# A change to a kernel

A Trainium2 kernel in raw Bass for eight cores. Each change is traced through the code before it is run; then its result is given, and at the end why.

## The inputs

From the reference program:

~~~python
kernel_name = 'mk_adj_resnorm_d2_adj_256_c4acf1'
~~~

The reference program's inputs, by name, type and shape, before any split over the cores:

~~~text
x: float32 [128, 128, 256]
adj: float32 [128, 128, 128]
L0_gnn_w_se: float32 [3, 256]
L0_gnn_b_se: float32 [3]
L0_gnn_conv1_w: float32 [256, 256, 1]
L0_gnn_bn1_g: float32 [256]
L0_gnn_bn1_b: float32 [256]
L0_gnn_bn1_m: float32 [256]
L0_gnn_bn1_v: float32 [256]
L0_gnn_conv2_w: float32 [256, 256, 17]
L0_gnn_bn2_g: float32 [256]
L0_gnn_bn2_b: float32 [256]
L0_gnn_bn2_m: float32 [256]
L0_gnn_bn2_v: float32 [256]
L0_gnn_w_msg: float32 [256, 256]
L0_gnn_b_msg: float32 [256]
L0_gnn_w_ih: float32 [768, 512]
L0_gnn_b_ih: float32 [768]
L0_gnn_w_hh: float32 [768, 256]
L0_gnn_b_hh: float32 [768]
L1_gnn_weight: float32 [256, 256]
L1_gnn_bias: float32 [256]
~~~

## The kernel

This version passes the check below. Parts that the changes do not touch are left out, as marked.

~~~python
# ... lines 1 to 3 stand in the diff
F32 = mybir.dt.float32
F32R = mybir.dt.float32r
ALU = mybir.AluOpType
ACT = mybir.ActivationFunctionType
CORES = 8
BATCH = 128
P = 128
KT = 2
D = KT * P
GB = 4
COLS = GB * P
BATCHES = BATCH // CORES
GROUPS = BATCHES // GB
PAIRS = BATCHES // 2
# ... lines 18 to 20 left out
OUTS = 16
NODE_WINDOWS = P // OUTS
WINDOW = OUTS + TAPS - 1
FREQS = WINDOW // 2
FREQ_ROWS = 2 * FREQS
ROWS = P
WINDOWS = NODE_WINDOWS * FREQ_ROWS // ROWS
OPACK = P // TAPS
OGROUPS = -(-D // OPACK)
OPAD = OGROUPS * OPACK + 1
OSTEP = -(-OGROUPS // PAIRS)
TAP_BANKS = 3
OFIRST = 2
Y_BUFFERS = 3
WEIGHTS_FREE, ROWS_FREE, FIRST_FREE = 6, 8, 12
SE = 3
SE_ROWS = 2 * 32 + SE
# ... lines 38 to 43 left out
W_OUT = D + SE_COLS
WARM_UP = 10
def wait(engine, semaphore, count):
    if not isinstance(count, int) or count > 0:
        engine.wait_ge(semaphore, count)
def rounded_parts(engine, chain, high, low, value):
    sem, n = chain
    engine.tensor_copy(high, value).then_inc(sem, 1)
    engine.wait_ge(sem, n + 1)
    engine.tensor_tensor(low, value, high.bitcast(F32), ALU.subtract).then_inc(sem, 1)
    return sem, n + 2
class Memory:
    START = 16512
    FREQ_BYTES = 2 * OPAD * 4
    BLOCK = FREQS * FREQ_BYTES
# ... lines 59 to 64 stand in the diff
        self.nc = nc
        self.free = [list(span) for span in free]
    def __call__(self, name, shape, dt=F32):
        size = 4
        for n in shape[1:]:
            size *= n
        for span in self.free:
            if span[0] + size <= span[1]:
                offset = span[0]
                span[0] += -(-size // 32) * 32
                return self.nc.alloc_sbuf_tensor_at(name, shape, dt, offset=offset)
        raise ValueError(f"no room for {name}: {size} of {self.free}")
def layer_tensors(nc):
# ... lines 78 to 93 left out
    for front, plan in zip(fronts, plans):
        end = front
        for free, tensors in plan.items():
            memory = Memory(nc, [(end, front + free * Memory.FREQ_BYTES)])
# ... lines 98 to 100 left out
        rest.append((end, front + Memory.BLOCK))
    t["s_nodes"] = Memory(nc, [(Memory.KEPT, Memory.END)])("s_nodes", [P, BATCHES, SE_COLS])
    vectors = Memory(nc, [(Memory.VECTORS, Memory.KEPT)])
    for name, shape in (("ident", [P, P]), ("se_mask", [P, SE_HALF]), ("bmsg", [P, D]), ("bl1", [P, D]), ("bn2", [P, 4, KT]),
                        ("bg_raw", [P, 8, KT]), ("bg", [P, 4, KT])):
        t[name] = vectors(name, shape)
    work = Memory(nc, [(Memory.WORK, Memory.VECTORS)])
    for name, shape in (("w_msg_raw", [P, KT, D]), ("w_hh_raw", [P, KT, 3 * D]), ("w_ih_raw", [P, 2 * KT, 3 * D]),
                        ("inv_raw", [ROWS, WINDOWS, P]), ("mean_matrix", [P, P])):
        t[name] = work(name, shape)
    t["w_1_raw"] = t["w_msg_raw"]
# ... lines 112 to 147 stand in the diff
        s_w_in = sem("conv1_loaded")
        s_se_in = sem("se_bias_loaded")
        s_dft = sem("row_dft_loaded")
        s_tdft = sem("tap_dft_loaded")
# ... lines 152 to 162 left out
        s_hh = sem("h_high")
        s_hl = sem("h_low")
        s_f = sem("spectrum_done")
        s_s = sem("spectrum_copied")
# ... lines 167 to 181 stand in the diff
                cols = slice((q % 2) * 2 * P, (q % 2 + 1) * 2 * P)
                sp.dma_start(x[q % 2][:], xT[q // 2][:, :, cols].rearrange("k p c -> p k c")).then_inc(s_x[q % 2], 16)
            def load_taps(q, first=0):
                if q >= 2:
                    sp.wait_ge(s_tm, groups(q - 2)[-1] + 1)
                sp.dma_start(taps_in[q % 2][:, first:len(groups(q))], taps[:, groups(q)[first]:groups(q)[-1] + 1]).then_inc(s_taps[q % 2], 16)
            sp.dma_start(tdft[:], tap_dft).then_inc(s_tdft, 16)
            sp.dma_start(taps_in[0][:, 0:OFIRST], taps[:, 0:OFIRST]).then_inc(s_taps_first, 16)
            sp.dma_start(bn[:, 0:4], bn1).then_inc(s_bn_in, 16)
            sp.dma_start(ident[:], identity).then_inc(s_ident, 16)
            sp.dma_start(w_raw[:, :, 0:D], conv1_wT).then_inc(s_w_in, 16)
            sp.wait_ge(s_pool, 5)
            sp.dma_start(w_raw[:, :, D:D + SE], w_seT.rearrange("(k p) m -> p k m", p=P)[:, :, 0:SE]).then_inc(s_w_in, 16)
            for row in (0, 32):
                sp.dma_start(se_raw[row:row + 1, 0:SE], se_bias[0:SE].rearrange("s o -> o s")).then_inc(s_se_in, 16)
            load_taps(0, OFIRST)
            load_x(0)
            sp.dma_start(dft_raw[:], row_dft).then_inc(s_dft, 16)
            load_x(1)
            load_taps(1)
# ... lines 202 to 209 stand in the diff
            pool.memset(w_raw[:, :, D:W_OUT], 0.0).then_inc(s_pool, 1)
            pool.memset(se_raw[:], 0.0).then_inc(s_pool, 1)
            pool.wait_ge(s_pool, 5)
            pool.wait_ge(s_bn_in, 16)
            for n, (to, of, other, op) in enumerate(((3, 3, 4, ALU.add), (3, 3, 5, ALU.pow), (0, 0, 3, ALU.mult),
                                                     (2, 2, 0, ALU.mult), (1, 1, 2, ALU.subtract))):
                pool.tensor_tensor(bn[:, to], bn[:, of], bn[:, other], op).then_inc(s_bn, 1)
                pool.wait_ge(s_bn, n + 1)
# ... lines 218 to 225 stand in the diff
                    act.wait_ge(s_c, 2 * (q - 1))
                act.activation(xp[q % 2][0][:], x[q % 2][:], ACT.Copy).then_inc(s_xh, 1)
            def taps_high(of):
                for g in of:
                    act.wait_ge(s_tm, g + 1)
                    act.activation(weights_of(0, g), transformed(g), ACT.Copy).then_inc(s_th, 1)
            def h_high(q):
                for b in range(2 * q, 2 * q + 2):
                    act.wait_ge(s_c, b + 1)
                    if q >= 2:
                        act.wait_ge(s_f, KT * (q - 1))
                    act.activation(hp[q % 2][0][:, b % 2, :], c_banks[b % 3][:, 0:D], ACT.Relu).then_inc(s_hh, 1)
            taps_high(groups(0)[:OFIRST])
            x_high(0)
            taps_high(groups(0)[OFIRST:])
            x_high(1)
            h_high(0)
            for q in range(PAIRS):
                if q + 2 < PAIRS:
                    x_high(q + 2)
# ... lines 246 to 257 stand in the diff
                    dve.tensor_tensor(weights_of(1, g), transformed(g), weights_of(0, g).bitcast(F32), ALU.subtract).then_inc(s_tl, 1)
            dve.wait_ge(s_pool, 3)
            dve.memset(ones[:].bitcast(F32), 0.0).then_inc(s_w, 1)
            dve.wait_ge(s_w, 1)
            for row in (0, 32):
                dve.tensor_copy(ones[row:row + 1, :], all_ones[row:row + 1, :]).then_inc(s_w, 1)
            dve.wait_ge(s_ident, 16)
            dve.wait_ge(s_bn, 5)
            for n in range(2):
                for k in range(KT):
                    at = n * D + k * P
                    dve.tensor_scalar(diag[:, at:at + P], ident[:], bn[:, n, k:k + 1], None, ALU.mult).then_inc(s_diag, 1)
            taps_low(groups(0)[:OFIRST])
            dve.wait_ge(s_bc, 1)
            dve.tensor_copy(bias[:, 0:D], b_bank[:, D:2 * D]).then_inc(s_w, 1)
            dve.wait_ge(s_se_in, 32)
            dve.tensor_copy(bias[:, D:W_OUT], se_raw[:]).then_inc(s_w, 1)
            dve.wait_ge(s_w, 5)
            dve.tensor_tensor(bias[32:64, 0:D], b_bank[32:64, D:2 * D], bias[32:64, 0:D].bitcast(F32), ALU.subtract).then_inc(s_w, 1)
            dve.tensor_tensor(bias[32:64, D:W_OUT], se_raw[32:64, :], bias[32:64, D:W_OUT].bitcast(F32), ALU.subtract).then_inc(s_w, 1)
            dve.wait_ge(s_w_in, 32)
            for k in range(KT):
                dve.tensor_tensor(w_raw[:, k, 0:D], w_raw[:, k, 0:D], b_bank[:, 0:D], ALU.mult).then_inc(s_w, 1)
            dve.wait_ge(s_w, 7 + KT)
            chain = rounded_parts(dve, (s_w, 7 + KT), w[0][:], w[1][:], w_raw[:])
            assert chain[1] == CONV1_SPLIT
            dve.wait_ge(s_dft, 16)
            chain = rounded_parts(dve, chain, dft[0][:], dft[1][:], dft_raw[:])
            assert chain[1] == SETUP
            def h_low(q):
                for b in range(2 * q, 2 * q + 2):
                    dve.wait_ge(s_hh, b + 1)
                    dve.tensor_copy(s_nodes[:, b, :], c_banks[b % 3][:, D:W_OUT])
                    dve.scalar_tensor_tensor(hp[q % 2][1][:, b % 2, :], c_banks[b % 3][:, 0:D], 0.0,
                                             hp[q % 2][0][:, b % 2, :].bitcast(F32), ALU.max, ALU.subtract).then_inc(s_hl, 1)
            taps_low(groups(0)[OFIRST:])
            h_low(0)
# ... lines 295 to 302 stand in the diff
                for b in range(2):
                    wait(pe, s_hl, 2 * q + b - 2)
                    to = c_banks[(2 * q + b) % 3][:, 0:W_OUT]
                    n = 0
                    for l, r in ((0, 0), (0, 1), (1, 0)):
                        for k in range(KT):
                            nc.tensor.matmul(to, xp[i][l][:, k, b * P:(b + 1) * P], w[r][:, k, :], start=n == 0, stop=False)
                            n += 1
                    nc.tensor.matmul(to, ones[:], bias[:], start=False, stop=True).then_inc(s_c, 1)
            def taps_of(q, of):
                for g in of:
                    wait(pe, s_tl, g - TAP_BANKS + 1)
                    for k in range(KT):
                        rows = slice(k * FREQ_ROWS, (k + 1) * FREQ_ROWS)
                        mm = nc.tensor.matmul(transformed(g)[:, rows], taps_in[q % 2][:, g - groups(q)[0], k * P:(k + 1) * P],
                                              tdft[:], start=True, stop=True)
                    mm.then_inc(s_tm, 1)
            def dft_of(q):
                i = q % 2
                pe.wait_ge(s_hl, 2 * (q + 1))
                if q == 0:
                    pe.wait_ge(s_w, SETUP)
                for k in range(KT):
                    if q >= 1:
                        pe.wait_ge(s_s, KT * (q - 1) + k + 1)
# ... lines 328 to 331 left out
                    mm.then_inc(s_f, 1)
# ... lines 333 to 346 left out
            for q in range(PAIRS):
                if q + 1 < PAIRS:
                    conv1(q + 1)
# ... lines 350 to 357 stand in the diff
            return memory("gl_" + name, shape, dt)
        def sem(name):
            return ctx.enter_context(nc.semaphore("gl_" + name))
        def bank(name):
# ... lines 362 to 368 stand in the diff
        s_high, s_low, s_square = (work_space(f"s_{name}", [P, BATCHES, SE]) for name in ("high", "low", "square"))
        norm, norm_high, norm_low = (work_space(f"s_norm{part}", [P, BATCHES]) for part in ("", "_high", "_low"))
        w_msg, w_ih, w_hh, w_1, inv, msgp = ([ready[f"{name}_{part}"] for part in ("high", "low")]
                                             for name in ("w_msg", "w_ih", "w_hh", "w_1", "inv", "msg"))
        ident, bmsg, bl1, bn_raw, bg_raw, bg = (ready[name] for name in ("ident", "bmsg", "bl1", "bn2", "bg_raw", "bg"))
        s_nodes, se_mask, turned, spread = (ready[name] for name in ("s_nodes", "se_mask", "se_turned", "se_spread"))
        x = [ready[f"x_{i}"] for i in range(2)]
        xp = [[ready[f"x{i}_{part}"] for part in ("high", "low")] for i in range(2)]
        e, a, adj, a_parts = (ready[name] for name in ("e", "a", "adj", "a_parts"))
        ap = [a_parts[:, part] for part in range(2)]
        minus_half = sb("minus_half", [P, GB])
        eps = sb("eps", [P, GB])
        carrier = sb("wait_carrier", [P, 1])
        yf = [sb(f"spectra_in_{j}", [ROWS, 2 * WINDOWS, D]) for j in range(2)]
        yfp = pair("yf", [ROWS, 2 * WINDOWS, D])
        xc = sb("xc", [P, KT, COLS])
        xcp = [pair(f"xc{i}", [P, KT, COLS]) for i in range(2)]
        adj_o = sb("adj_o", [P, COLS])
        adjp = pair("adj", [P, COLS])
        nmpp = [pair(f"nmp{i}", [P, KT, COLS]) for i in range(2)]
# ... lines 389 to 391 left out
        hn = sb("hn", [P, COLS])
        u = sb("u", [P, KT, COLS])
        stats = sb("stats", [P, 3, GB, 6])
        moments = sb("moments", [P, 3, GB, 2])
        rstd = sb("rstd", [P, 3, GB])
        shift = sb("shift", [P, 2, GB])
        x2 = sb("x2", [P, GB, D])
        x2b = sb("x2b", [P, GB, D])
        up = pair("u", [P, KT, COLS])
        supp = pair("sup", [P, GB, D])
        y = sb("y", [P, GB, D])
# ... lines 403 to 408 stand in the diff
        mean_bank = work[4]
        nmp = [e, a]
        msg_sum = [e, a]
        def msg_banks(m):
            return (gate_banks[0], gate_banks[2]) if m == 1 else (work[0], work[1])
        def conv_banks(m):
            return (work[0], work[1]) if m else (work[3], work[4])
        def bank_r(g, k):
            return work[1] if (g, k) == (0, 1) else gate_banks[k]
        def bank_z(g, k):
            return work[0] if (g, k) == (0, 0) else gate_banks[2 * k]
# ... lines 420 to 442 left out
        def yf_parts(m, j):
            place = yfp if j == 0 else nmpp[m % 2 if m else 1]
            return [t[:] if j == 0 else t[:].rearrange("p k (b d) -> p (k b) d", d=D) for t in place]
        def nmp_sums(k, h):
# ... lines 447 to 452 stand in the diff
        s_mm = sem("products_done")
        s_b = sem("b_copied")
        s_y = sem("products_summed")
# ... lines 456 to 458 left out
        s_mean_matrix = sem("mean_matrix_set")
# ... lines 460 to 470 left out
        s_yf = [sem(f"spectra_loaded_{j}") for j in range(2)]
        s_adj = sem("adj_loaded")
        s_adjo = sem("adj_o_loaded")
        S = {}
# ... lines 475 to 483 left out
        block = ctx.enter_context(nc.Block())
# ... lines 485 to 493 left out
        def raw(piece):
            name, part = pieces[piece]
            return ready[name + "_raw"][:, part]
# ... lines 497 to 505 stand in the diff
        @block.sync
        def _(sp):
            def load_x(m):
                wait(sp, S["u_done"], KT * (m - 1))
                sp.dma_start(x[m % 2][:], xT[m].rearrange("k p c -> p k c")).then_inc(s_x[m % 2], 16)
            def load_adj(m):
                wait(sp, S["a"], m)
# ... lines 513 to 520 stand in the diff
            to = products_f.rearrange("b w f r o -> (b w) f r o")
            for f in range(FREQS):
                if f == ROWS_FREE:
                    sp.wait_ge(s_mm, ROWS_FREE)
                    load_x(0)
                if f == FIRST_FREE:
                    sp.wait_ge(s_mm, FIRST_FREE)
                    load_adj(0)
                    load_x(1)
                sp.wait_ge(s_y, 2 * (f + 1))
                sp.dma_start(to[:, f], yf_out[f % Y_BUFFERS][:]).then_inc(stored[f % Y_BUFFERS], 16)
                if f < len(pieces):
                    name, part = pieces[f]
                    src = sources[name].rearrange("(k p) m -> p k m", p=P)[:, part]
                    if f == W_1:
                        sp.wait_ge(s_wl, split_after[W_MSG] + 1)
                    sp.dma_start(raw(f), src).then_inc(s_load[f], 16)
            for i in range(Y_BUFFERS):
                sp.wait_ge(stored[i], 16 * len(range(i, FREQS, Y_BUFFERS)))
# ... lines 540 to 542 left out
            def step(g, i, now, ahead, behind, last):
# ... lines 544 to 549 left out
                if behind:
                    wait(sp, S["adj_low"], g - 1)
                    sp.dma_start(adj_o[:], adjT[g - 1]).then_inc(s_adjo, 16)
                if last:
                    for batches in result_parts(g - 2):
                        cut = slice(batches.start, batches.stop)
                        if g - 2 == GROUPS - 2:
                            sp.wait_ge(S["res_beside"], GB)
                        else:
                            sp.wait_ge(S["res"], GB * min(g - 2, GROUPS - 2) + batches.stop)
                        sp.dma_start(out[bass.ts(g - 2, GB)][cut].rearrange("b n d -> n b d"), res_of(g - 2)[:, cut]).then_inc(s_out, 16)
            steps(step)
            sp.wait_ge(s_out, 16 * (GROUPS + 1))
        @block.gpsimd
        def _(pool):
            def spread_lines(m):
                half, cut = (m * GB) // SE_HALF, slice((m * GB) % SE_HALF, (m * GB) % SE_HALF + GB)
                pool.wait_ge(s_turned_in, 1)
                wait(pool, S["pe_dist"], m)
# ... lines 569 to 577 stand in the diff
                    pool.memset(bg_raw[:, 6, :], -0.5).then_inc(s_chain, 1)
                if f == 5:
                    pool.wait_ge(s_chain, 2)
                    pool.tensor_tensor(bn_raw[:, 3], bn_raw[:, 3], bg_raw[:, 6], ALU.pow).then_inc(s_chain, 1)
# ... lines 582 to 586 left out
                if f == 7:
                    pool.wait_ge(s_chain, 5)
                    pool.tensor_tensor(bn_raw[:, 1], bn_raw[:, 1], bn_raw[:, 2], ALU.subtract).then_inc(s_chain, 1)
# ... lines 590 to 600 left out
            pool.wait_ge(s_mm, FREQS)
# ... lines 602 to 605 left out
            def step(g, i, now, ahead, behind, last):
                def adj_low():
                    pool.wait_ge(S["adj_high"], g)
                    high, low = adj_parts(g - 1)
                    pool.tensor_tensor(low, adj_o[:], high.bitcast(F32), ALU.subtract).then_inc(S["adj_low"], 1)
                def biased_rows():
                    if now:
                        wait(pool, S["y"], 2 * (g - 1))
# ... lines 614 to 641 left out
                if behind and now:
                    adj_low()
            steps(step)
# ... lines 645 to 653 stand in the diff
                act.activation(xp[m % 2][0][:], x[m % 2][:], ACT.Copy).then_inc(S["x_high"], 1)
            def messages_high(m):
                for h in range(2):
                    act.wait_ge(S["msg_sum"], KT * m + h + 1)
                    wait(act, S["pe_nmp"], KT * m)
                    act.activation(msgp[0][:, h, :], msg_sum[h][:], ACT.Relu).then_inc(S["msg_high"], 1)
            def exponentials(m):
                act.wait_ge(S["pe_dist"], m + 1)
                act.wait_ge(S["msg_low"], KT * (m + 1))
                act.activation(e[:], work[2][:], ACT.Exp).then_inc(S["e"], 1)
            def neighbours_high(m):
                for k in range(KT):
                    act.wait_ge(S["pe_nmp"], KT * m + k + 1)
                    for h in range(2):
                        act.activation(nmp_of(k, h), nmp_sums(k, h)[:, 1], ACT.Copy).then_inc(S["nmp_part"], 1)
                for k in range(KT):
                    act.wait_ge(S["nmp_sum"], GB * m + 2 * (k + 1))
                    act.activation(nmpp[m % 2][0][:, k, :], nmp[k][:], ACT.Copy).then_inc(S["nmp_high"], 1)
            def spectra_high(m, j):
                act.wait_ge(s_yf[j], 16 * (m + 1))
                if j == 0:
                    wait(act, S["pe_yf"], 2 * m - 1)
                else:
                    wait(act, S["pe_yf"], 2 * m)
                    wait(act, S["pe_z"], KT * (m - 1))
                act.activation(yf_parts(m, j)[0], yf[j][:], ACT.Copy).then_inc(S["yf_high"], 1)
            def conv_nodes(m, j):
                act.wait_ge(S["pe_yf"], 2 * m + j + 1)
                act.activation(xc[:, j, :], conv_banks(m)[j][:], ACT.Copy).then_inc(S["conv_nodes"], 1)
            def conv_high(m):
                for k in range(KT):
                    act.wait_ge(S["xc_sum"], KT * m + k + 1)
                    act.activation(xc[:, k, :], xc[:, k, :], ACT.Relu, bias=bn_raw[:, 1, k:k + 1]).then_inc(S["xc"], 1)
# ... lines 687 to 694 stand in the diff
                act.wait_ge(s_mm, f + 1)
                wait(act, s_y, 2 * (f - 1))
                parts = slice(1, 2) if f == 0 else slice(0, 2)
                act.activation(b_copy[f % 2][:, parts], b_banks[f % 2][:, parts], ACT.Copy).then_inc(s_b, 1)
                for piece in turns.get(f, ()):
# ... lines 700 to 703 left out
                    act.activation(split(piece, "high"), raw(piece), ACT.Copy).then_inc(s_wh, 1)
                if f == FIRST_FREE - 3:
                    x_high(0)
                if f == FIRST_FREE - 1:
                    act.wait_ge(s_turned, 1)
                    act.activation(turned[:].rearrange("p h n -> p (h n)"), work[2][:], ACT.Copy).then_inc(s_turned_in, 1)
# ... lines 710 to 724 left out
            def step(g, i, now, ahead, behind, last):
                def gate_tanh(k):
                    act.wait_ge(S["pe_r"], KT * g + k + 1)
                    if k == 0:
                        wait(act, S["n_done"], KT * g)
                    act.activation(r[:, k, :], bank_r(g, k)[:], ACT.Tanh, bias=bg[:, 0, k:k + 1], scale=0.5).then_inc(S["r_tanh"], 1)
                def hidden_half(k):
                    act.wait_ge(S["pe_hn"], KT * g + k + 1)
                    wait(act, S["rn"], KT * g + k)
                    act.activation(hn[:], gate_banks[1 + k][:], ACT.Identity, bias=bg[:, 3, k:k + 1], scale=0.5).then_inc(S["hn_half"], 1)
                def candidate(k):
                    act.wait_ge(S["n_in"], KT * g + k + 1)
                    if k == 0:
                        wait(act, S["nx"], KT * g)
# ... lines 739 to 820 left out
        def _(dve):
# ... lines 822 to 857 left out
            def message_sums(m):
                dve.wait_ge(S["pe_msg"], m + 1)
                wait(dve, S["nmp_low"], KT * m)
# ... lines 861 to 863 left out
            def messages_low(m):
                for h in range(2):
                    dve.wait_ge(S["msg_high"], KT * m + h + 1)
                    dve.scalar_tensor_tensor(msgp[1][:, h, :], msg_sum[h][:], 0.0, msgp[0][:, h, :].bitcast(F32), ALU.max, ALU.subtract).then_inc(S["msg_low"], 1)
            def adjacency(m):
# ... lines 869 to 875 left out
                dve.tensor_tensor(ap[1], a[:], ap[0].bitcast(F32), ALU.subtract).then_inc(S["a_low"], 1)
            def neighbours_low(m):
# ... lines 878 to 881 left out
                for k in range(KT):
                    dve.wait_ge(S["nmp_high"], KT * m + k + 1)
                    dve.tensor_tensor(nmpp[m % 2][1][:, k, :], nmp[k][:], nmpp[m % 2][0][:, k, :].bitcast(F32), ALU.subtract).then_inc(S["nmp_low"], 1)
            def x_low(m):
                dve.wait_ge(S["x_high"], m + 1)
                dve.tensor_tensor(xp[m % 2][1][:], x[m % 2][:], xp[m % 2][0][:].bitcast(F32), ALU.subtract).then_inc(S["x_low"], 1)
            def conv_low(m):
                dve.wait_ge(S["xc_high"], m + 1)
                dve.tensor_tensor(xcp[m % 2][1][:], xc[:], xcp[m % 2][0][:].bitcast(F32), ALU.subtract).then_inc(S["xc_low"], 1)
            def spectra_low(m, j):
                dve.wait_ge(S["yf_high"], 2 * m + j + 1)
                high, low = yf_parts(m, j)
                dve.tensor_tensor(low, yf[j][:], high.bitcast(F32), ALU.subtract).then_inc(S["yf_low"], 1)
            def conv_sums(m):
                dve.wait_ge(S["pe_convT"], m + 1)
# ... lines 897 to 904 stand in the diff
                if f >= Y_BUFFERS:
                    dve.wait_ge(stored[f % Y_BUFFERS], 16 * (f // Y_BUFFERS))
                to = yf_out[f % Y_BUFFERS]
                if f == 0:
                    dve.tensor_copy(to[:, 0, :], a_sum[:, 0, :]).then_inc(s_y, 1)
                    dve.tensor_copy(to[:, 1, :], b_sum[:, 1, :]).then_inc(s_y, 1)
                else:
                    dve.tensor_tensor(to[:, 0, :], a_sum[:, 0, :], b_sum[:, 1, :], ALU.subtract).then_inc(s_y, 1)
                    dve.tensor_tensor(to[:, 1, :], a_sum[:, 1, :], b_sum[:, 0, :], ALU.add).then_inc(s_y, 1)
# ... lines 914 to 917 left out
                if f == CENTRE_TURN:
                    dve.wait_ge(s_mean, 1)
                    for k in range(KT):
                        dve.tensor_tensor(raw(W_1)[:, k], raw(W_1)[:, k], mean_bank[:, 0:D], ALU.subtract).then_inc(s_centred, 1)
                    dve.wait_ge(s_centred, KT)
                for piece in turns.get(f, ()):
                    dve.wait_ge(s_wh, split_after[piece] + 1)
                    dve.tensor_tensor(split(piece, "low"), raw(piece), split(piece, "high").bitcast(F32), ALU.subtract).then_inc(s_wl, 1)
# ... lines 926 to 943 left out
            def step(g, i, now, ahead, behind, last):
# ... lines 945 to 956 left out
                def blend(k):
# ... lines 958 to 963 left out
                    for part, (cut, _) in enumerate(z_parts(g, k)):
                        if part == 1:
                            u_low(g, 0)
                        done = KT * g + k + 1 + part
# ... lines 968 to 1026 left out
                if behind:
                    if now:
                        u_low(g - 1, 1)
                        dve.wait_ge(S["rstd"], g)
                        wait(dve, S["x2b"], GB * (g - 1))
                        for b in range(GB):
                            dve.tensor_scalar(x2[:, b, :], row_banks(now)[b // 2][:, (b % 2) * D:(b % 2 + 1) * D],
                                              moments[:, 0, b, 0:1], rstd[:, 0, b:b + 1], ALU.subtract, ALU.mult).then_inc(S["x2"], 1)
# ... lines 1035 to 1069 left out
        @block.tensor
        def _(pe):
            def products(out_, pairs, first=True, last=True):
                calls = [c for l, r_ in pairs for c in ((l[0], r_[0]), (l[0], r_[1]), (l[1], r_[0]))]
                for j, (l, r_) in enumerate(calls):
                    mm = nc.tensor.matmul(out_, l, r_, start=first and j == 0, stop=last and j == len(calls) - 1)
                return mm
# ... lines 1077 to 1098 stand in the diff
                            j += 1
                mm.then_inc(s_mm, 1)
            def turn_lines():
                pe.wait_ge(s_lines, 20)
                for part, lines in enumerate((left, right)):
                    for half in range(2):
                        mm = nc.tensor.transpose(work[2][:, bass.ts(2 * part + half, P)],
                                                 lines[:, bass.ts(half, SE_HALF), :].rearrange("p b r -> p (b r)"), ident[:])
                mm.then_inc(s_turned, 1)
            def message(m):
                pe.wait_ge(S["x_low"], m + 1)
                for b in range(GB):
                    to = msg_banks(m)[b // 2][:, (b % 2) * D:(b % 2 + 1) * D]
                    mm = products(to, [([p[:, k, b * P:(b + 1) * P] for p in xp[m % 2]], [p[:, k, :] for p in w_msg]) for k in range(KT)])
                mm.then_inc(S["pe_msg"], 1)
            def distances(m):
                pe.wait_ge(S["spread"], m + 1)
                wait(pe, S["e"], m)
                nc.tensor.matmul(work[2][:], turned[:, (m * GB) // SE_HALF, :], spread[:], start=True, stop=True).then_inc(S["pe_dist"], 1)
            def transform_back(m, j):
                pe.wait_ge(S["yf_low"], 2 * m + j + 1)
                parts = [p.rearrange("r (b w) o -> r w b o", w=WINDOWS) for p in yf_parts(m, j)]
                products(conv_banks(m)[j][:].rearrange("p (b o) -> p b o", b=2),
                         [([p[:, v, :] for p in inv], [p[:, v] for p in parts]) for v in range(WINDOWS)]).then_inc(S["pe_yf"], 1)
# ... lines 1123 to 1129 left out
            def neighbour_sums(m):
                pe.wait_ge(S["a_low"], m + 1)
                pe.wait_ge(S["msg_low"], KT * (m + 1))
                for k in range(KT):
                    for b in range(GB):
                        cols = slice(b * P, (b + 1) * P)
                        d0 = (b % 2) * D + k * P
                        to = nmp_banks[k][b // 2][:, (b % 2) * D:(b % 2 + 1) * D]
                        high, low = [p[:, b // 2, d0:d0 + P] for p in msgp]
# ... lines 1139 to 1144 stand in the diff
                    pe.wait_ge(s_load[W_1], 16)
                    pe.wait_ge(s_mean_matrix, 1)
                    for k in range(KT):
                        mm = nc.tensor.matmul(mean_bank[:, 0:D], ready["mean_matrix"][:], raw(W_1)[:, k], start=k == 0, stop=k == KT - 1)
# ... lines 1149 to 1176 left out
            products(gate_banks[1][:], x_terms(0, 2 * KT)).then_inc(S["pe_hn"], 1)
# ... lines 1178 to 1180 left out
            def step(g, i, now, ahead, behind, last):
                def gate_r(k):
                    if k == 0:
                        wait(pe, S["n_in"], KT * g)
# ... lines 1185 to 1328 left out
def _fourier_constants():
# ... lines 1330 to 1332 left out
        both = np.stack([np.cos(angle), sign * np.sin(angle)], axis=2)
        both[:, 0, 1] = np.cos(np.pi * at)
        return both.reshape(len(at), FREQ_ROWS)
    tap_dft = np.zeros((P, FREQ_ROWS, OPACK))
    for o in range(OPACK):
        tap_dft[o * TAPS:(o + 1) * TAPS, :, o] = waves(np.arange(TAPS), 1)
    row_dft = np.zeros((P, FREQ_ROWS, NODE_WINDOWS))
# ... lines 1340 to 1343 left out
    weight = np.full(FREQ_ROWS, 2.0)
# ... lines 1345 to 1347 left out
        v, part = divmod(w, NODE_WINDOWS // WINDOWS)
# ... lines 1349 to 1352 left out
def _layouts(inputs):
# ... lines 1354 to 1360 left out
    taps = np.zeros((P, OGROUPS, D), conv2.dtype)
    taps[0:OPACK * TAPS] = padded.reshape(OGROUPS, OPACK, D, TAPS).transpose(1, 3, 0, 2).reshape(OPACK * TAPS, OGROUPS, D)
    bn1 = [cols(c["L0_gnn_bn1_" + name]) for name in "gbmv"]
# ... lines 1364 to 1366 left out
    w_se, b_se = c["L0_gnn_w_se"], c["L0_gnn_b_se"]
    w_seT = np.zeros((D, SE_ROWS), w_se.dtype)
    se_bias = np.zeros((P, 1), b_se.dtype)
# ... lines 1370 to 1394 left out
def kernel(**inputs):
# ... lines 1396 to 1405 left out
    products_f = nc.dram_tensor("products_f", (BATCHES, NODE_WINDOWS, FREQS, 2, D), F32, kind="Internal").ap()
    blocks = Memory(nc, [(Memory.START, Memory.WORK)])
    weights = [blocks(f"taps_spectrum_{part}", [P, KT * FREQ_ROWS, OPAD], F32R) for part in ("high", "low")]
    spectra = blocks("spectra", [P, KT, FREQ_ROWS, P])
    ready, work, free = layer_tensors(nc)
    sources = {"w_msg": t["w_msgT"], "w_se": t["w_seT"], "w_hh": t["w_hhT"], "w_ih": t["w_ihT"], "w_1": t["w_l1"],
               "ident": t["identity"], "bse": t["se_bias"], "bmsg": t["msg_bias"], "bl1": t["l1_bias"],
               "bg_raw": t["gate_bias"], "bn2": t["bn2"], "inverse": t["inverse_dft"]}
    transform_rows_and_taps(nc, t["xT"], t["conv1_wT"], t["bn1"], t["identity"], t["row_dft"], t["taps"], t["tap_dft"],
                            weights, spectra)
# ... lines 1416 to 1418 left out
~~~

## The check

Each version is built for the chip and then run in the instruction-level simulator with its race detector on. The run must end, and the outputs must be finite and agree with the reference within bounds. A version can fail by a data race, a semaphore race, a deadlock, NaN or inf, wrong values, a read of memory that it has not written, or a refusal by the build. The simulator fills memory that was never written with NaN and refuses most reads of bytes that still belong to an earlier tile.

## Change 1, to the kernel above

~~~diff
--- before.py
+++ after.py
@@ -1,3 +1,4 @@
+from collections import namedtuple
 from contextlib import ExitStack
 import concourse.bass as bass
 from concourse import mybir
@@ -59,6 +60,7 @@
     SPECTRA = START + 2 * KT * BLOCK
     WORK = SPECTRA + KT * FREQ_ROWS * P * 4
     END = 229344
+    HF = WORK + 22016
     KEPT = END - 256
     VECTORS = KEPT - 2752
     def __init__(self, nc, free):
@@ -112,36 +114,34 @@
     rest[-1] = (rest[-1][0], Memory.VECTORS)
     return t, work, rest
 FIRST_STAGE = {}
+RowsStage = namedtuple("RowsStage", "sync gpsimd scalar vector tensor spectrum sums s_f s_s s_tm s_th s_tl")
 def transform_rows_and_taps(nc, *tensors):
     FIRST_STAGE["tensors"] = tensors
-def rows_and_taps(nc, xT, conv1_wT, bn1, identity, row_dft, taps, tap_dft, weights, spectra, w_seT, se_bias, s_nodes):
-    with ExitStack() as ctx:
-        memory = Memory(nc, [(Memory.WORK, Memory.KEPT)])
-        def sb(name, shape, dt=F32):
+def rows_and_taps(nc, ctx, banks, xT, conv1_wT, bn1, identity, row_dft, taps, tap_dft, weights, spectra, w_seT, se_bias, s_nodes):
+    if True:
+        lower = Memory(nc, [(Memory.WORK, Memory.HF)])
+        upper = Memory(nc, [(Memory.HF, Memory.KEPT)])
+        def sb(name, shape, dt=F32, memory=upper):
             return memory("tr_" + name, shape, dt)
         def sem(name):
             return ctx.enter_context(nc.semaphore("tr_" + name))
-        def bank(name):
-            return ctx.enter_context(nc.psum_tensor("tr_" + name, [P, COLS], F32))
         w_raw = sb("conv1_raw", [P, KT, W_OUT])
         w = [sb(f"conv1_{part}", [P, KT, W_OUT], F32R) for part in ("high", "low")]
+        x = [sb(f"x_{i}", [P, KT, 2 * P]) for i in range(2)]
+        xp = [[sb(f"x_{part}_{i}", [P, KT, 2 * P], F32R) for part in ("high", "low")] for i in range(2)]
         se_raw = sb("se_bias", [P, SE_COLS])
         bn = sb("bn1", [P, 6, KT])
         ident = sb("identity", [P, P])
         diag = sb("diagonals", [P, 2 * D])
         bias = sb("bn1_shift", [P, W_OUT], F32R)
-        ones = sb("ones_rows", [P, P], F32R)
         all_ones = sb("all_ones", [P, P])
-        dft_raw = sb("row_dft_raw", [P, COLS // 2])
-        dft = [sb(f"row_dft_{part}", [P, COLS // 2], F32R) for part in ("high", "low")]
-        x = [sb(f"x_{i}", [P, KT, 2 * P]) for i in range(2)]
-        xp = [[sb(f"x_{part}_{i}", [P, KT, 2 * P], F32R) for part in ("high", "low")] for i in range(2)]
-        hp = [[sb(f"h_{part}_{i}", [P, 2, D], F32R) for part in ("high", "low")] for i in range(2)]
         tdft = sb("tap_dft", [P, FREQ_ROWS * OPACK])
-        taps_in = [sb(f"taps_{i}", [P, OSTEP, D]) for i in range(2)]
-        c_banks = [bank(f"conv1_{i}") for i in range(3)]
-        f_banks = [bank(f"rows_{k}") for k in range(KT)]
-        t_banks = [bank(f"taps_{i}") for i in range(TAP_BANKS)]
+        taps_in = [sb(f"taps_{i}", [P, OSTEP, D], memory=lower) for i in range(2)]
+        hp = [[sb(f"h_{part}_{i}", [P, 2, D], F32R, lower) for part in ("high", "low")] for i in range(2)]
+        dft_raw = sb("row_dft_raw", [P, COLS // 2], memory=lower)
+        dft = [sb(f"row_dft_{part}", [P, COLS // 2], F32R, lower) for part in ("high", "low")]
+        ones = sb("ones_rows", [P, P], F32R, lower)
+        c_banks, f_banks, t_banks = banks
         b_bank = c_banks[2]
         s_bn_in = sem("bn1_loaded")
         s_ident = sem("identity_loaded")
@@ -167,15 +167,19 @@
         s_tm = sem("taps_transformed")
         s_th = sem("taps_high")
         s_tl = sem("taps_low")
-        block = ctx.enter_context(nc.Block())
         def groups(q):
             return range(q * OSTEP, min((q + 1) * OSTEP, OGROUPS))
+        def sums(k):
+            return f_banks[k][:].rearrange("p (b r w) -> p b r w", b=2, r=FREQ_ROWS)
+        def spectrum(act, q, k):
+            act.wait_ge(s_f, KT * q + k + 1)
+            act.activation(spectra[:, k, :, bass.ts(q, 2 * NODE_WINDOWS)].rearrange("p r (b w) -> p b r w", b=2),
+                           sums(k), ACT.Copy).then_inc(s_s, 1)
         def transformed(g):
             return t_banks[g % TAP_BANKS][:, 0:KT * FREQ_ROWS * OPACK].rearrange("p (r o) -> p r o", o=OPACK)
         def weights_of(part, g):
             return weights[part][:, :, bass.ts(g, OPACK)]
-        @block.sync
-        def _(sp):
+        def sync(sp):
             def load_x(q):
                 if q >= 2:
                     sp.wait_ge(s_xl, q - 1)
@@ -202,8 +206,7 @@
             for q in range(2, PAIRS):
                 load_x(q)
                 load_taps(q)
-        @block.gpsimd
-        def _(pool):
+        def gpsimd(pool):
             pool.memset(all_ones[:], 1.0).then_inc(s_pool, 1)
             pool.memset(bn[:, 4, :], EPS).then_inc(s_pool, 1)
             pool.memset(bn[:, 5, :], -0.5).then_inc(s_pool, 1)
@@ -218,8 +221,7 @@
             for q in range(PAIRS):
                 pool.wait_ge(s_xh, q + 1)
                 pool.tensor_tensor(xp[q % 2][1][:], x[q % 2][:], xp[q % 2][0][:].bitcast(F32), ALU.subtract).then_inc(s_xl, 1)
-        @block.scalar
-        def _(act):
+        def scalar(act):
             def x_high(q):
                 act.wait_ge(s_x[q % 2], 16 * (q // 2 + 1))
                 if q >= 2:
@@ -246,12 +248,10 @@
                 if q + 1 < PAIRS:
                     h_high(q + 1)
                     taps_high(groups(q + 1))
-                for k in range(KT):
-                    act.wait_ge(s_f, KT * q + k + 1)
-                    act.activation(spectra[:, k, :, bass.ts(q, 2 * NODE_WINDOWS)].rearrange("p r (b w) -> p b r w", b=2),
-                                   f_banks[k][:].rearrange("p (b r w) -> p b r w", b=2, r=FREQ_ROWS), ACT.Copy).then_inc(s_s, 1)
-        @block.vector
-        def _(dve):
+                if q + 1 < PAIRS:
+                    for k in range(KT):
+                        spectrum(act, q, k)
+        def vector(dve):
             def taps_low(of):
                 for g in of:
                     dve.wait_ge(s_th, g + 1)
@@ -295,8 +295,7 @@
             for q in range(1, PAIRS):
                 h_low(q)
                 taps_low(groups(q))
-        @block.tensor
-        def _(pe):
+        def tensor(pe):
             def conv1(q):
                 i = q % 2
                 pe.wait_ge(s_xl, q + 1)
@@ -350,8 +349,8 @@
                     pe.wait_ge(s_taps[(q + 1) % 2], 16 * ((q + 1) // 2 + 1))
                     taps_of(q + 1, groups(q + 1))
                 dft_of(q)
+        return RowsStage(sync, gpsimd, scalar, vector, tensor, spectrum, sums, s_f, s_s, s_tm, s_th, s_tl)
 def products_and_layers(nc, weights, spectra, ready, work_space, free, xT, adjT, sources, products_f, out):
-    rows_and_taps(nc, *FIRST_STAGE["tensors"], sources["w_se"], sources["bse"], ready["s_nodes"])
     with ExitStack() as ctx:
         memory = Memory(nc, free)
         def sb(name, shape, dt=F32):
@@ -362,7 +361,8 @@
             return ctx.enter_context(nc.psum_tensor("gl_" + name, [P, COLS], F32))
         def pair(name, shape):
             return [sb(f"{name}_{part}", shape, F32R) for part in ("high", "low")]
-        hf = [[work_space(f"hf_{part}_{i}", [P, KT, 2, P], F32R) for part in ("high", "low")] for i in range(2)]
+        hf_both = [work_space(f"hf_{part}", [P, KT, 4, P], F32R) for part in ("high", "low")]
+        hf = [[t_[:, :, 2 * i:2 * i + 2, :] for t_ in hf_both] for i in range(2)]
         b_copy = [work_space(f"b_copy_{i}", [P, 2, D]) for i in range(2)]
         yf_out = [work_space(f"yf_out_{i}", [P, 2, D]) for i in range(Y_BUFFERS)]
         left, right = (work_space(name, [P, BATCHES, SE_LINES]) for name in ("se_left", "se_right"))
@@ -403,6 +403,8 @@
         res = sb("res", [P, GB, D])
         gate_banks = [bank(f"gate_{i}") for i in range(3)]
         work = [bank(f"work_{i}") for i in range(5)]
+        rows = rows_and_taps(nc, ctx, ((work[3], gate_banks[1], gate_banks[0]), (work[2], work[4]), (gate_banks[2], work[0], work[1])),
+                             *FIRST_STAGE["tensors"], sources["w_se"], sources["bse"], ready["s_nodes"])
         nmp_banks = [(work[3], work[4]), (work[2], gate_banks[1])]
         a_banks = [b_[:].rearrange("p (r o) -> p r o", r=2) for b_ in (work[3], gate_banks[0])]
         b_banks = [b_[:].rearrange("p (r o) -> p r o", r=2) for b_ in (gate_banks[1], gate_banks[2])]
@@ -447,6 +449,7 @@
             return nmp_banks[k][h][:].rearrange("p (b s n) -> p s b n", b=2, s=2)
         def nmp_of(k, h):
             return nmp[k][:, h * D:(h + 1) * D].rearrange("p (b n) -> p b n", b=2)
+        s_hh_first = sem("hf_high_first")
         s_hh = sem("hf_high")
         s_hl_first = sem("hf_low_first")
         s_hl = sem("hf_low")
@@ -497,9 +500,14 @@
         def split(piece, which):
             name, part = pieces[piece]
             return ready[f"{name}_{which}"][:, part]
+        EARLY = 2 * NODE_WINDOWS * (PAIRS - 1)
+        def first_rows(part, f):
+            return hf[f][part][:, :, :, 0:EARLY], spectra[:, :, 2 * f:2 * f + 2, 0:EARLY]
+        def last_pair(part, k):
+            return hf_both[part][:, k, :, EARLY:P].rearrange("p r (b w) -> p b r w", b=2), rows.sums(k)[:, :, 0:4, :]
         def low_rows(engine, f, done):
-            engine.wait_ge(s_hh, f + 1)
-            engine.tensor_tensor(hf[f % 2][1][:], spectra[:, :, 2 * f:2 * f + 2, :], hf[f % 2][0][:].bitcast(F32), ALU.subtract).then_inc(done, 1)
+            engine.wait_ge(s_hh, f - 1)
+            engine.tensor_tensor(hf[f % 2][1], spectra[:, :, 2 * f:2 * f + 2, :], hf[f % 2][0].bitcast(F32), ALU.subtract).then_inc(done, 1)
         def steps(step):
             for g in range(GROUPS + 2):
                 step(g, g % 2, g < GROUPS, g + 1 < GROUPS, 0 <= g - 1 < GROUPS, 0 <= g - 2)
@@ -513,8 +521,11 @@
                 sp.dma_start(adj[:], adjT[m]).then_inc(s_adj, 16)
             def load_spectra(m, j):
                 wait(sp, S["yf_low"], 2 * (m - 1) + j + 1)
-                rows = products_f[bass.ts(2 * m + j, 2)].rearrange("b (v w) f r o -> (w f r) (b v) o", v=WINDOWS)
-                sp.dma_start(yf[j][:], rows).then_inc(s_yf[j], 16)
+                spectrum = products_f[bass.ts(2 * m + j, 2)].rearrange("b (v w) f r o -> (w f r) (b v) o", v=WINDOWS)
+                sp.dma_start(yf[j][:], spectrum).then_inc(s_yf[j], 16)
+            rows.sync(sp)
+            sp.wait_ge(rows.s_f, KT * PAIRS)
+            sp.wait_ge(rows.s_tl, OGROUPS)
             for name in small:
                 sp.dma_start(ready[name][:], sources[name]).then_inc(s_vec, 16)
             sp.dma_start(ready["inv_raw"][:], sources["inverse"]).then_inc(s_inv_in, 16)
@@ -569,9 +580,11 @@
                 pool.tensor_tensor(spread[:].rearrange("p (b n) -> p b n", b=GB),
                                    turned[:, 2 + half, :].bitcast(F32).unsqueeze(1).broadcast_to([P, GB, P]),
                                    se_mask[:, cut].unsqueeze(2).broadcast_to([P, GB, P]), ALU.mult).then_inc(S["spread"], 1)
-            pool.memset(ready["mean_matrix"][:], 1.0 / D).then_inc(s_mean_matrix, 1)
+            rows.gpsimd(pool)
             for f in range(2, FREQS):
                 low_rows(pool, f, s_hl)
+                if f == 3:
+                    pool.memset(ready["mean_matrix"][:], 1.0 / D).then_inc(s_mean_matrix, 1)
                 if f == 4:
                     pool.wait_ge(s_vec, 16 * len(small))
                     pool.tensor_scalar(bn_raw[:, 3], bn_raw[:, 3], EPS, None, ALU.add).then_inc(s_chain, 1)
@@ -645,9 +658,8 @@
         @block.scalar
         def _(act):
             def high_rows(f):
-                if f >= 2:
-                    act.wait_ge(s_mm, f - 1)
-                act.activation(hf[f % 2][0][:], spectra[:, :, 2 * f:2 * f + 2, :], ACT.Copy).then_inc(s_hh, 1)
+                act.wait_ge(s_mm, f - 1)
+                act.activation(hf[f % 2][0], spectra[:, :, 2 * f:2 * f + 2, :], ACT.Copy).then_inc(s_hh, 1)
             def x_high(m):
                 act.wait_ge(s_x[m % 2], 16 * (m // 2 + 1))
                 wait(act, S["pe_z"], KT * (m - 1))
@@ -687,8 +699,19 @@
                 act.wait_ge(S["xc"], KT * (m + 1))
                 wait(act, S["pe_z"], KT * (m - 1))
                 act.activation(xcp[m % 2][0][:], xc[:], ACT.Copy).then_inc(S["xc_high"], 1)
-            high_rows(0)
-            high_rows(1)
+            rows.scalar(act)
+            act.wait_ge(rows.s_s, KT * (PAIRS - 1))
+            for f in range(2):
+                to, of = first_rows(0, f)
+                act.activation(to, of, ACT.Copy).then_inc(s_hh_first, 1)
+            for k in range(KT):
+                act.wait_ge(rows.s_f, KT * (PAIRS - 1) + k + 1)
+                for b in range(2):
+                    to, of = last_pair(0, k)
+                    act.activation(to[:, b], of[:, b], ACT.Copy).then_inc(s_hh_first, 1)
+            for k in range(KT):
+                rows.spectrum(act, PAIRS - 1, k)
+            act.wait_ge(rows.s_s, KT * PAIRS)
             for f in range(FREQS):
                 if f + 2 < FREQS:
                     high_rows(f + 2)
@@ -897,8 +920,16 @@
                 dve.wait_ge(S["x_high"], m + 1)
                 for k in range(KT):
                     dve.scalar_tensor_tensor(xc[:, k, :], conv_banks(m)[k][:], bn_raw[:, 0, k:k + 1], x[m % 2][:, k, :], ALU.mult, ALU.add).then_inc(S["xc_sum"], 1)
-            low_rows(dve, 0, s_hl_first)
-            low_rows(dve, 1, s_hl_first)
+            rows.vector(dve)
+            for f in range(2):
+                dve.wait_ge(s_hh_first, f + 1)
+                (to, of), (high, _) = first_rows(1, f), first_rows(0, f)
+                dve.tensor_tensor(to, of, high.bitcast(F32), ALU.subtract).then_inc(s_hl_first, 1)
+            for k in range(KT):
+                dve.wait_ge(s_hh_first, 2 + 2 * (k + 1))
+                (to, of), (high, _) = last_pair(1, k), last_pair(0, k)
+                for b in range(2):
+                    dve.tensor_tensor(to[:, b], of[:, b], high[:, b].bitcast(F32), ALU.subtract).then_inc(s_hl_first, 1)
             for f in range(FREQS):
                 a_sum, b_sum = a_banks[f % 2], b_copy[f % 2]
                 dve.wait_ge(s_b, f + 1)
@@ -1077,22 +1108,29 @@
             def weight(w, k, m):
                 return [p[:, k, m * P:(m + 1) * P] for p in w]
             def x_terms(i, m):
-                return [(weight(w_hh, k, m), rows(xp[i], k)) for k in range(KT)]
+                return [(weight(w_hh, k, m), row_parts(xp[i], k)) for k in range(KT)]
             def conv_terms(i, m):
-                return [(weight(w_ih, k, m), rows(xcp[i], k)) for k in range(KT)]
+                return [(weight(w_ih, k, m), row_parts(xcp[i], k)) for k in range(KT)]
             def neighbour_terms(i, m):
-                return [(weight(w_ih, KT + k, m), rows(nmpp[i], k)) for k in range(KT)]
-            def rows(pair_, k):
+                return [(weight(w_ih, KT + k, m), row_parts(nmpp[i], k)) for k in range(KT)]
+            def row_parts(pair_, k):
                 return [p[:, k, :] for p in pair_]
             def multiply(f):
-                pe.wait_ge(s_hh, f + 1)
+                if f == 0:
+                    pe.wait_ge(rows.s_th, OGROUPS)
+                    pe.wait_ge(s_hh_first, 6)
+                wait(pe, s_hh, f - 1)
                 wait(pe, s_y, 2 * (f - 1))
                 for r_, bank_ in ((0, a_banks[f % 2]), (1, b_banks[f % 2])):
                     parts = slice(r_, r_ + 1) if f == 0 else slice(0, 2)
                     j = 0
                     for l, m in ((0, 0), (0, 1), (1, 0)):
+                        if (f, r_, m) == (0, 0, 1):
+                            pe.wait_ge(rows.s_tl, OGROUPS)
                         if (r_, l) == (0, 1):
-                            pe.wait_ge(s_hl_first if f < 2 else s_hl, f + 1 if f < 2 else f - 1)
+                            if f == 0:
+                                pe.wait_ge(s_hl_first, 6)
+                            wait(pe, s_hl, f - 1)
                         for k in range(KT):
                             cut = slice(k * FREQ_ROWS + 2 * f + parts.start, k * FREQ_ROWS + 2 * f + parts.stop)
                             mm = nc.tensor.matmul(bank_[:, parts], hf[f % 2][l][:, k, r_, :], weights[m][:, cut, 0:D], start=j == 0, stop=j == 5)
@@ -1139,6 +1177,7 @@
                         nc.tensor.matmul(to.rearrange("p (s n) -> p s n", s=2), high, a_parts[:, :, cols], start=True, stop=False)
                         mm = nc.tensor.matmul(to[:, 0:P], low, ap[0][:, cols], start=False, stop=True)
                     mm.then_inc(S["pe_nmp"], 1)
+            rows.tensor(pe)
             for f in range(FREQS):
                 multiply(f)
                 if f == MEAN_TURN:
~~~

### Trace

1. Hunks, in order.
   - Import of namedtuple; `HF = WORK + 22016`.
   - The first stage loses its ExitStack, Block and banks. It returns five engine functions and takes `banks`.
   - Its SBUF is split into `lower` (WORK..HF) and `upper` (HF..KEPT).
   - The last pair's spectra copy moves out of `scalar`.
   - `hf_both` replaces four hf tensors.
   - The stage now runs inside the second Block. Its c banks are work[3], gate 1, gate 0; its f banks are work[2], work[4]; its t banks are gate 2, work[0], work[1].
   - New `s_hh_first`; `low_rows`, `high_rows` and `multiply` are recounted.
   - sync gains two waits, the `mean_matrix` memset moves to f == 3, and `rows` becomes `row_parts`.

2. Sizes. The rearrange of 512 columns as b=2, r, w=8 gives FREQ_ROWS = 32, so TAPS is 17, OPACK 7, OGROUPS 37, OPAD 260, OSTEP 5 and PAIRS 8. BLOCK = 33280, SPECTRA = 149632, WORK = 182400, HF = 204416, KEPT = 229088, VECTORS = 226336. s_nodes in 256 bytes gives SE_COLS 4 and W_OUT 260.
   - Lower: taps 10240 + hp 8192 + dft_raw 1024 + dft 2048 + ones 512 = 22016, exactly full.
   - Upper: w_raw and w 6240, x 4096, xp 8192, se_raw 32, bn 64, ident 512, diag 2048, bias 1056, all_ones 512, tdft 896 = 23648, against 24672.

   Both fit.

3. Does `hf_both` land on live bytes? The work tensors are 2048 + 6144 + 12288 + 1024 + 512 = 22016, so hf_high starts at HF if the unseen lines put nothing else in `work`. It covers w_raw, w_high and a little of w_low. hf_low covers w_low and part of x_0. Act's first write follows `h_high(7)`, which waited s_c up to 16, so all conv1 matmuls are complete. Those matmuls had waited on s_xl and CONV1_SPLIT. DVE writes hf_low after s_hh_first, which carries the same order. b_copy and yf_out fall on x and xp and wait for s_mm or s_b. Closed.

4. VECTORS starts at HF+21920, over bias, all_ones and tdft. `sp.wait_ge(rows.s_f, KT * PAIRS)` (16) and s_tl 37 precede the small loads and inv_raw. With s_f at 16, hp, dft, ones and bias are finished; with s_tl at 37, taps_in and tdft are too. mean_matrix exactly covers ones; Pool reaches its memset after s_hh >= 2, which lies behind s_mm. PE's `s_mean_matrix` wait comes at MEAN_TURN, whose value is left out. It also needs the W_1 load, which itself waits on a split of W_MSG, so a turn before f=2 looks unlikely.

5. Counts.
   - s_hh_first: 2 early + 2·2 = 6.
   - s_hl_first: also 2 + 4 = 6.
   - DVE waits 1, 2, then 4 and 6; PE waits 6 and 6.
   - s_hh now starts at f=2: `high_rows(2)` makes it 1, and `multiply(2)` and `low_rows(2)` wait 1.
   - f=15 waits 14; 14 increments exist.
   - s_hl for f=2 waits 1; Pool gives one per f.

   The counts agree.

6. Cycle? `dft_of(7)` waits s_hl 16 and s_s 13, 14. Act's loop at q=6 performs `spectrum(6)` after h_high(7) and taps_high(7), so s_s reaches 14. Act then waits s_f 15 and 16, which PE gives. Act's `wait_ge(rows.s_s, 16)` counts its own copies. `high_rows(2)` waits s_mm 1, and multiply(0) needs only the first semaphores and s_th, s_tl 37. No cycle.

7. PE against readers in the shared banks. multiply(0) writes work[3] (batch 15) and gate 1 (batch 13); multiply(1) writes gate 0 and gate 2. s_hl 16 was awaited before dft_of(7). Gate 2 held group 36, and s_th 37 and s_tl 37 are awaited in multiply(0). Weight high parts follow s_th; low parts follow the s_tl wait at (0, 0, 1). work[2] and work[4] are rewritten only after later f's, behind s_hh, which follows s_s 16. Closed.

8. Operand forms. first_rows is [P, 2, 2, 112] on both sides. last_pair with b fixed is [P, 4, 8] on both. DVE's subtraction takes one PSUM input (`of`) and one SBUF input. Columns 0:112 of spectra are complete at s_s 14, and `spectrum(7)` writes 112:128, disjoint from DVE's early reads.

9. Who reads work[2] and work[4] at once? Act, in order: early f=0, f=1; two reads of work[2]; two of work[4]; then `rows.spectrum(act, PAIRS - 1, k)` reads work[2] whole, then work[4] whole. DVE: early f=0, early f=1, then `dve.wait_ge(s_hh_first, 4)` and two reads of work[2]; wait 6 and two reads of work[4]. The only wait inside `spectrum` is s_f, already met. No act wait on s_hl_first stands before the spectrum reads.

10. Can they overlap in time? Act's early copies have 448 elements, as do DVE's. After act's f=1 copy ends, DVE spends about (58+448)/0.96 = 527 ns on its f=1 subtraction. Act's four small PSUM copies cost about (172+32)/1.2 = 170 ns each, 680 ns in all if s_f is ready. DVE then reads work[2] from about 527 to 840 ns, while act's spectrum(0) starts near 680 ns on the same bank and the same partitions. Later s_f shifts this, but nothing forbids it. The Trainium skill's PSUM page counts ScalarE read with VectorE read in one bank and quadrant as a collision that raises an error and corrupts reads. In the printed earlier code, c and t banks pass from act to DVE by s_hh or s_th, with act returning only after the low part. This read pair is the first printed one with no such order.

11. Spectra afterwards: high_rows(2) follows s_s 16, and Pool's low_rows follows s_hh. s_nodes readers lie in left-out lines, though Pool's first s_hh wait already follows s_hl 16 through PE. Semaphores of both stages now coexist; the total cannot be formed from the printed lines.

12. Weighing. Space, counts, aliasing and PE ordering hold. The one fault is act's whole-bank copies of work[2] and work[4], unordered against DVE's subtractions from the same banks. The values read are unaltered in a model that ignores bank conflicts, so whether it counts depends on the checker treating two reads as a bank conflict. The forecast is a PSUM bank conflict, with a pass as the near alternative.

Verdict before the run: it fails with a data race (chance of passing: 48 in 100).

### Result

The version failed with a data race.

~~~text
PsumBankConflict: PSUM bank conflict (core 0): DVE READ(gl_work_2) and the earlier Activation READ(gl_work_2) both use PSUM bank 5, partitions 0-31, and nothing orders them: the earlier instruction is Activation instruction #82 and engine DVE is only synchronized with Activation instructions through #79.
Prior Instruction I-665 : ACT Activation wait:S[tr_spectrum_done]>=15 out=[dt.float32@spectra_51_set+112:[[8192, 128], [8, 2], [128, 32], [1, 8]]] in=[dt.float32@gl_work_2_set:[[512, 128], [1, 512]], 0, 1, 0] func=ActivationFunctionType.Copy  update:S[tr_spectrum_copied]++1
Current Instruction I-1234 : DVE TensorTensor wait:S[gl_hf_high_first]>=4 out=[dt.float32r@hf_low_90_set+112:[[1024, 128], [128, 4], [1, 8]]] in=[dt.float32@gl_work_2_set:[[512, 128], [1, 32]], dt.float32@hf_high_89_set+112:[[1024, 128], [128, 4], [1, 8]]] op=AluOpType.subtract  update:S[gl_hf_low_first]++1
~~~

## Trying a fix

Steps 9 and 10 found it: Activation instruction #82, I-665, is `rows.spectrum` reading `gl_work_2`, while DVE's I-1234 waits `gl_hf_high_first` >= 4, hence reaches only #79. Act must wait for DVE's low parts, `s_hl_first` 4 and 6, before copying work[2] and work[4].

~~~diff
--- before.py
+++ after.py
@@ -711,4 +711,5 @@
                     act.activation(to[:, b], of[:, b], ACT.Copy).then_inc(s_hh_first, 1)
             for k in range(KT):
+                act.wait_ge(s_hl_first, 2 + 2 * (k + 1))
                 rows.spectrum(act, PAIRS - 1, k)
             act.wait_ge(rows.s_s, KT * PAIRS)
~~~

DVE raises `s_hl_first` to 2 with the early parts, 4 after work[2], 6 after work[4], so each whole-bank copy follows DVE's reads of that bank. DVE needs only `s_hh_first`, which act has already raised, and earlier first-stage counts, so no cycle arises. PE's count of 6 is unchanged and no space moves. The remaining risk is a second fault in left-out lines, such as an early user of the overlaid `se_left` or `se_right`. Chance of passing: 77 in 100.

The patched version passed the check.

The run confirms that the added wait removes the reported conflict and brings in no deadlock or other fault that the check finds; it was not run on a chip. The patch cures the fault. It gives up the overlap of each of ScalarE's whole-bank copies with VectorE's subtractions up to and including those from the same bank. The loop over `k` covers work[4] as well, and no other printed place needs mending.

## Why change 1 failed

Two engines on one PSUM bank and quadrant need an order, even read against read: the run's message and the Trainium skill's PSUM page both say so. In the kernel before the change only ScalarE read the row banks, so its own `s_f` waits and TensorE's `s_s` waits were enough. By that page such overlapping reads raise PSUM_COLLISION and mostly return wrong data, so the failing version could go wrong on a chip too.

The trace in hindsight. The forecast of a data race was right. Step 9 decided it, with step 10 estimating that the reads can overlap in time.

Step 3 is false in "It covers w_raw, w_high and a little of w_low": hf_high has 4096 bytes, w_raw and w_high together 4160, so it ends 64 bytes before the end of w_high. "hf_low covers w_low and part of x_0" leaves out those 64 bytes. The order argued there still holds.

Step 2's "so TAPS is 17" does not follow from FREQ_ROWS = 32 alone: with `FREQS = WINDOW // 2`, 18 fits that as well. Nor does the 256-byte space alone give SE_COLS 4, since 3 fits too. OPACK and the rounded sizes are the same either way, so the layout holds.

Step 3's placing of `work`, step 4's turn of `mean_matrix` and step 11's semaphore total rest on left-out lines. The patched version keeps all three and passes, which settles them for the build and the simulator. The failing run also settles step 12's doubt: the checker reports two reads.

To carry over. When a change lets a second engine access a PSUM bank that one engine alone used to drain, check that every access by the first engine to the same bank and quadrant, later whole-bank copies included, is ordered against the second engine's accesses, reads against reads too.
